# A change to a kernel

A Trainium2 kernel in raw Bass. Each change is traced through the code before it is run; then its result is given, and at the end why.

## The inputs

From the reference program:

~~~python
kernel_name = 'mk_vit_tower_cls_d2_tok_img1024_r4_7b53d7'
~~~

The reference program's inputs, by name, type and shape:

~~~text
x: float32 [16, 3, 96, 96]
cls_tok: float32 [1, 1, 256]
L0_tok_W: float32 [256, 768]
L0_tok_b: float32 [256]
L0_tok_cls_token: float32 [1, 1, 256]
L0_tok_pos_embedding: float32 [1, 37, 256]
L0_attn_x_r: float32 [256]
L0_attn_x_w: float32 [256]
L0_attn_x_k: float32 [256]
L0_attn_x_v: float32 [256]
L0_attn_x_a: float32 [256]
L0_attn_x_g: float32 [256]
L0_attn_k_k: float32 [256]
L0_attn_k_a: float32 [256]
L0_attn_r_k: float32 [16, 16]
L0_attn_W_r: float32 [256, 256]
L0_attn_W_k: float32 [256, 256]
L0_attn_W_v: float32 [256, 256]
L0_attn_W_o: float32 [256, 256]
L0_attn_w_lora_a: float32 [256, 64]
L0_attn_w_lora_b: float32 [64, 256]
L0_attn_w_lora_bias: float32 [256]
L0_attn_a_lora_a: float32 [256, 64]
L0_attn_a_lora_b: float32 [64, 256]
L0_attn_a_lora_bias: float32 [256]
L0_attn_g_lora_a: float32 [256, 128]
L0_attn_g_lora_b: float32 [128, 256]
L0_attn_g_lora_bias: float32 [256]
L0_attn_gn_weight: float32 [256]
L0_attn_gn_bias: float32 [256]
L0_ffn_ln1_g: float32 [256]
L0_ffn_ln1_b: float32 [256]
L0_ffn_w1: float32 [1024, 256]
L0_ffn_b1: float32 [1024]
L0_ffn_ln2_g: float32 [1024]
L0_ffn_ln2_b: float32 [1024]
L0_ffn_w2: float32 [256, 1024]
L0_ffn_b2: float32 [256]
L1_attn_Wq: float32 [256, 256]
L1_attn_Wk: float32 [256, 256]
L1_attn_Wv: float32 [256, 256]
L1_attn_Wo: float32 [256, 256]
L1_attn_bo: float32 [256]
L1_attn_adaptive_threshold: float32 []
L1_ffn_w_router: float32 [16, 256]
L1_ffn_gate_up_proj: float32 [16, 256, 1024]
L1_ffn_down_proj: float32 [16, 512, 256]
L1_ffn_w_gate: float32 [512, 256]
L1_ffn_w_up: float32 [512, 256]
L1_ffn_w_down: float32 [256, 512]
~~~

## The kernel

This version passes the check below. Parts that the changes do not touch are left out, as marked.

~~~python
from contextlib import ExitStack
import concourse.bass as bass
from concourse import mybir
P = 128
B = 16
T = 38
D = 256
NT = 5
NP = NT * P
NTOK = B * T
TPT = P // B
GT = 4
NH, HD = 16, 16
KD = D // P
KP = 768 // P
HID = 1024
KH = HID // P
NE, F = 16, 512
KF = F // P
KEEP = T // 2
C = 80
RING = 4
XTRA = -(-(NTOK // (C + 1)) // RING) * RING
TRASH = (NE + XTRA) * C
EPS = 1e-5
EXP_MINUS_HALF = 0.6065306597126334
NEG = -3.0e38
PA, PW, PB, PK, PV, PR = range(6)
NV = 6
HG = 8
CW = D // HG
ST = 2 * HD * HD
ROW = HG * NV * CW
F32 = mybir.dt.float32
I32 = mybir.dt.int32
ALU = mybir.AluOpType
ACT = mybir.ActivationFunctionType
X = mybir.AxisListType.X
MIX, LN1G, LN1B, B1, LN2G, LN2B, NPV = 0, 10, 12, 14, 22, 30, 38
C_E, C_VALID, C_TROW, C_K, C_HM, C_PADROW, NCST = 0, 16, 21, 26, 34, 42, 47
KK_, KA_, RK_, GNW, GNB = range(5)
class Link:
    def __init__(self, eng, sem):
        self.eng, self.sem, self.n = eng, sem, 0
    def __call__(self, ins):
        self.n += 1
        ins.then_inc(self.sem, 1)
        self.eng.wait_ge(self.sem, self.n)
def pipeline(eng, stages, count, unroll, peel):
    last = max(lag for _, lag in stages)
    assert peel % unroll == 0 and count % unroll == 0 and peel >= last
    for k in range(peel):
        for fn, lag in stages:
            if k >= lag:
                fn(k - lag, (k - lag) % unroll)
    with eng.Fori(peel // unroll, count // unroll) as i:
        for u in range(unroll):
            for fn, lag in stages:
                fn(i * unroll + (u - lag), (u - lag) % unroll)
    for k in range(count, count + last):
        for fn, lag in stages:
            if k - lag < count:
                fn(k - lag, (k - lag) % unroll)
def pipeline_rings(eng, stages, more):
    for k in range(RING):
        for fn, lag in stages:
            if k >= lag:
                fn(k - lag, k - lag)
    with eng.Fori(1, more + NE // RING) as i:
        for u in range(RING):
            for fn, lag in stages:
                fn(i * RING + (u - lag), (u - lag) % RING)
    for k in range(max(lag for _, lag in stages)):
        for fn, lag in stages:
            if k < lag:
                fn(more * RING + (NE + k - lag), (k - lag) % RING)
def scan_groups(j, group):
    for g in range(j * TPT // GT, min((j + 1) * TPT, T + GT - 1) // GT):
        group(g, min(GT, T - g * GT))
def build(nc, a, out):
    with ExitStack() as ctx:
        def sb(name, shape, dt=F32):
            return ctx.enter_context(nc.sbuf_tensor(name, shape, dt))
        def sem(name):
            return ctx.enter_context(nc.semaphore(name))
        def dram(name, shape):
            return nc.dram_tensor(name, shape, F32, kind="Internal").ap()
        psum = ctx.enter_context(nc.psum_tensor("psum", [P, 8 * 512], F32))
        def ps(bank, lo, hi, rows=P):
            return psum[0:rows, bank * 512 + lo:bank * 512 + hi]
        packed_dram = dram("packed_dram", [NP, ROW])
        o_dram = dram("o_dram", [NP, D])
        v_dram = dram("v_dram", [NP, D])
        xs_dram = dram("xs_dram", [TRASH + P, D])
        ys_dram = dram("ys_dram", [TRASH + P, D])
        ident, tri, ones = sb("ident", [P, P]), sb("tri", [P, P]), sb("ones", [P, P])
        neghalf = sb("neghalf", [P, NH])
        cst = sb("cst", [P, NCST])
# ... lines 99 to 123 left out
        r2 = sb("r2", [P, 10240])
        def carve(region, at, *shape):
            n = 1
            for s in shape:
                n *= s
            v = region[:, at:at + n]
            if len(shape) == 1:
                return v
            names = ["x", "y", "z", "w"][:len(shape)]
            return v.rearrange(f"p ({' '.join(names)}) -> p {' '.join(names)}",
                               **dict(zip(names, shape)))
# ... lines 135 to 153 left out
        hgT, sqT = carve(r2, 0, KH, NP), carve(r2, KH * NP, KH, NP)
        qT, kT = carve(r2, 0, KD, B * T), carve(r2, 1216, KD * B * T)
        qm = carve(r2, 2432, 2, 864)
        wk1, wk2 = carve(r2, 4160, 5, T), carve(r2, 4350, 5, T)
        ex, keep, pm = carve(r2, 4540, 2, 5, T), carve(r2, 4920, 2, 5, T), carve(r2, 5300, 2, 5, T)
# ... lines 159 to 202 left out
        LOADED = 16 * TPT
# ... lines 204 to 217 left out
        qm_zero, qm_ready, sc_mm, sc_ready, nb_ready, keep_ready, exp_ready, pm_ready, rinv_ready, pn_ready = [
            sem(n) for n in ("qm_zero", "qm_ready", "sc_mm", "sc_ready", "nb_ready", "keep_ready", "exp_ready",
                             "pm_ready", "rinv_ready", "pn_ready")]
# ... lines 221 to 237 left out
        SCAN_DVE, SCAN_POOL = 6, 3
        GROUPS = -(-T // GT)
        STEPS = [min(TPT, T - TPT * j) for j in range(NT)]
        sr_flat = sr[:].rearrange("p s u x -> p (s u x)")
        def tcol(t, v):
            return scan_in[:, bass.ds(t * (NV * CW) + v * CW, CW)].rearrange("p (h j) -> p h j", h=2)
        def along_i(v):
            return v.unsqueeze(2).broadcast_to([P, 2, HD, HD])
        def along_j(v):
            return v.unsqueeze(3).broadcast_to([P, 2, HD, HD])
        def s4(v):
            return v.rearrange("p (h i j) -> p h i j", h=2, i=HD)
        def wgu_src(e):
            return a["gate_up"][e].rearrange("(k p) n -> p k n", p=P)
        def wdn_src(e):
            return a["down"][e].rearrange("(k p) n -> p k n", p=P)
        block = ctx.enter_context(nc.Block())
        @block.sync
        def _(sp):
            def load_patches(j):
                lo, hi = max(2 * B, j * P), min(NTOK, (j + 1) * P)
                src = a["xT"][:, KP * (lo - 2 * B):KP * (hi - 2 * B)]
                sp.dma_start(xT[:, :, lo:hi], src.rearrange("p (k n) -> p k n", k=KP)).then_inc(l_x[j], 16)
            load_patches(0)
            sp.dma_start(tokw, a["tokw"].rearrange("p (k n) -> p k n", k=KP)).then_inc(l_emb, 16)
# ... lines 263 to 307 left out
            def fetch_o(j):
                steps = STEPS[j]
                sp.wait_ge(o_copied, -(-(j * TPT + steps) // GT) + 1)
                src = o_scan[:, j * TPT * CW:(j * TPT + steps) * CW].rearrange("p (t c) -> p t c", t=steps)
                sp.dma_start(o_dram[j * P:j * P + steps * B].rearrange("(t b) (h c) -> (b h) t c", b=B, h=HG), src)\
                  .then_inc(o_out, 16)
                sp.wait_ge(o_out, 16 * (j + 1))
                sp.wait_ge(xT_mm, j + 1)
                sp.dma_start(xn_tok[0:steps * B, j], o_dram[j * P:j * P + steps * B]).then_inc(o_loaded, 16)
            repack(0)
            for buf, first, end in ((xs_dram, 0, TRASH + P), (ys_dram, NE * C, TRASH + P)):
                for lo in range(first, end, P):
                    hi = min(lo + P, end)
                    sp.dma_start(buf[lo:hi], a["zero"][0:hi - lo]).then_inc(zero_out, 16)
            repack(1)
            repack(2)
# ... lines 324 to 331 left out
            def load_w(e, s):
                sp.dma_start(wgu[:, s], wgu_src(e)).then_inc(w_loaded[s], 16)
                sp.dma_start(wdn[:, s], wdn_src(e)).then_inc(w_loaded[s], 16)
# ... lines 335 to 341 left out
            def load_v(n, s):
                if not isinstance(n, int) or n >= 2:
                    sp.wait_ge(pv_mm, n - 1)
                sp.dma_start(vS[0:T, s], v_img[n]).then_inc(v_loaded[s], 16)
            pipeline(sp, [(load_v, 0)], B, 2, 2)
            sp.wait_ge(ctl_ready, 1)
            more = sp.value_load(ctl[0:1, NE + XTRA:NE + XTRA + 1], min_val=0, max_val=XTRA // RING)
            for j in range(NT):
                sp.wait_ge(xs_out[j], 16)
            def load_x(e, s):
                if not isinstance(e, int) or e >= RING:
                    sp.wait_ge(ex_mm, e - RING + 1)
                sp.dma_start(xsS[0:C, s], xs_dram[bass.ds(e * C, C)]).then_inc(x_loaded[s], 16)
            def load_next(e, s):
                if not isinstance(e, int) or e >= RING:
                    expert = sp.value_load(ctl[0:1, bass.ds(e, 1)], min_val=0, max_val=NE - 1)
                    sp.wait_ge(y_mm, e - RING + 1)
                    load_w(expert, s)
            def store_y(e, s):
                sp.wait_ge(ys_ready, e + 1)
                sp.dma_start(ys_dram[bass.ds(e * C, C)], ysS[0:C, s % 2]).then_inc(ys_out[s % 2], 16)
            pipeline_rings(sp, [(load_x, 0), (load_next, 0), (store_y, 3)], more)
            for j in range(NT):
                sp.wait_ge(res_ready, j + 1)
                n = min(P, NTOK - j * P)
                sp.dma_start(out[j * P:j * P + n], xn_tok[0:n, j]).then_inc(stored, 16)
            sp.wait_ge(stored, 16 * NT)
        @block.tensor
        def _(pe):
            mm = nc.tensor.matmul
            def layer(dst, lhs, rhs, chunks, inc=None):
                for k in range(chunks):
                    ins = mm(dst, lhs(k), rhs(k), start=(k == 0), stop=(k == chunks - 1))
                return ins
            def turn(s, j):
                pe.wait_ge(xn_ready, NT * s + j + 1)
                if NT * s + j >= 2:
                    pe.wait_ge(xT_ready, NT * s + j - 1)
                for k in range(KD):
                    ins = nc.tensor.transpose(ps(j % 2, 256 + k * P, 256 + (k + 1) * P),
                                              xn_tok[:, j, k * P:(k + 1) * P], ident[:])
                ins.then_inc(xT_mm, 1)
            pe.wait_ge(consts_set, 2)
            def abs_row_of(i, bank, k0, kn):
                pe.wait_ge(abs_sum, i + 1)
                for k in range(kn):
                    ins = mm(ps(bank, k * P, (k + 1) * P, 1), absum[:, k0 + k:k0 + k + 1], ident[:],
                             start=True, stop=True)
                ins.then_inc(abs_row, 1)
            def abs_to_all(i, bank):
                pe.wait_ge(abs_one, i + 1)
                mm(ps(bank, 0, 1), ones[0:1, :], tern[0:1, 3 * i:3 * i + 1], start=True, stop=True)\
                    .then_inc(abs_all, 1)
            pe.wait_ge(l_emb, 16 * 6)
            for j in range(NT):
                pe.wait_ge(l_x[j], 16)
                if j >= 2:
                    pe.wait_ge(h_ready, j - 1)
                dst = ps(j % 2, 0, D)
                for k in range(KP):
                    mm(dst, xT[:, k, j * P:(j + 1) * P], tokw[:, k], start=(k == 0), stop=False)
                mm(dst, selT[0:40, j * P:(j + 1) * P], table[0:40], start=False, stop=True).then_inc(emb_mm, 1)
            pe.wait_ge(l_cst, 32)
            pe.wait_ge(h_ready, NT)
            for j in range(NT):
                turn(0, j)
            def project(j):
                if j == 0:
                    pe.wait_ge(l_rw, 16 * 7)
                pe.wait_ge(mix_ready, j + 1)
                if j >= 2:
                    pe.wait_ge(k_packed, j - 1)
                    pe.wait_ge(rv_packed, j - 1)
                    pe.wait_ge(lora_ready, j - 1)
                m = mix[:, j % 2]
                layer(ps(2 + j % 2, 0, D), lambda k: m[:, 0, k], lambda k: w4[:, 0, k], KD)
                layer(ps(2 + j % 2, D, 2 * D), lambda k: m[:, 2, k], lambda k: w4[:, 1, k], KD)
                layer(ps(4 + j % 2, 0, D), lambda k: m[:, 3, k], lambda k: w4[:, 2, k], KD)
                layer(ps(4 + j % 2, D, D + P, 64), lambda k: lora_a[:, k, 0:64], lambda k: m[:, 1, k], KD)
                layer(ps(4 + j % 2, D + P, D + 2 * P, 64), lambda k: lora_a[:, k, 64:128], lambda k: m[:, 4, k], KD)\
                    .then_inc(proj_mm, 1)
            def lora_out(j):
                pe.wait_ge(lora_ready, j + 1)
                if j >= 2:
                    pe.wait_ge(a_ready, j - 1)
                ins = mm(ps(6 + j % 2, 0, D), lwT[0:65, j % 2], wlb[:], start=True, stop=True)
                if j < 2:
                    ins.then_inc(o_mm, 1)
                mm(ps(6 + j % 2, D, 2 * D), laT[0:65, j % 2], alb[:], start=True, stop=True).then_inc(z_mm, 1)
            def scan_out(j):
                def group(g, steps):
                    pe.wait_ge(scan_dve, g * (GT * SCAN_DVE) + (steps * SCAN_DVE + 2))
                    pe.wait_ge(o_copied, g + 1)
                    src = sr_flat[:, bass.ds((g - j * TPT // GT) * (GT * ST), steps * ST)]
                    src = src.rearrange("p (x j) -> p j x", j=HD)
                    for jj in range(HD):
                        ins = mm(ps(0, 0, steps * CW), ident[:], src[:, jj], start=(jj == 0), stop=(jj == HD - 1))
                    ins.then_inc(o_mm, 1)
                scan_groups(j, group)
            def gate_turn():
                for j in range(NT):
                    pe.wait_ge(rv_packed, j + 1)
                    pe.wait_ge(a_ready, NT)
                    pe.wait_ge(w_packed, NT)
                    if j >= 2:
                        pe.wait_ge(rT_ready, j - 1)
                    for k in range(KD):
                        ins = nc.tensor.transpose(ps(6 + j % 2, k * P, (k + 1) * P),
                                                  g_tok[:, j, k * P:(k + 1) * P], ident[:])
                    ins.then_inc(rT_mm, 1)
            def gate_hidden():
                pe.wait_ge(rT_ready, NT)
                pe.wait_ge(lora_ready, NT)
                for lo, hi in ((0, 512), (512, NP)):
                    ins = layer(psum[:, 4 * 512 + lo:4 * 512 + hi], lambda k: lora_a[:, k, P:2 * P],
                                lambda k: rT[:, k, lo:hi], KD)
                ins.then_inc(ga_mm, 1)
            def gate():
                pe.wait_ge(sg_ready, 1)
                pe.wait_ge(l_mid, 48)
                for j in range(NT):
                    if j >= 2:
                        pe.wait_ge(g_ready, j - 1)
                    mm(ps(6 + j % 2, 0, D), sgT[:, j * P:(j + 1) * P], glb[:], start=True, stop=False)
                    mm(ps(6 + j % 2, 0, D), ones[0:1, :], brow[0:1, 0], start=False, stop=True).then_inc(g_mm, 1)
            project(0)
            lora_out(0)
            project(1)
            lora_out(1)
            project(2)
            lora_out(2)
            scan_out(0)
            project(3)
            lora_out(3)
            scan_out(1)
            project(4)
            lora_out(4)
            scan_out(2)
            gate_turn()
            scan_out(3)
            gate_hidden()
            scan_out(4)
            pe.wait_ge(k_packed, NT)
            abs_row_of(0, 2, 0, KD)
            abs_to_all(0, 2)
            gate()
            for j in range(NT):
                pe.wait_ge(y_ready, j + 1)
                if j >= 2:
                    pe.wait_ge(yT_ready, j - 1)
                for k in range(KD):
                    ins = nc.tensor.transpose(ps(1 + j % 2, 256 + k * P, 256 + (k + 1) * P),
                                              xn_tok[:, j, k * P:(k + 1) * P], ident[:])
                ins.then_inc(yT_mm, 1)
                pe.wait_ge(yT_ready, j + 1)
                if j >= 2:
                    pe.wait_ge(h_ready, NT + j - 1)
                layer(ps(3 + j % 2, 0, D), lambda k: xnT[:, k, B + j * P:B + (j + 1) * P],
                      lambda k: w4[:, 3, k], KD).then_inc(wo_mm, 1)
            for j in range(NT):
                turn(1, j)
            pe.wait_ge(xT_ready, 2 * NT)
            pe.wait_ge(h_ready, 2 * NT)
            pe.wait_ge(tern_ready, 1)
            for m in range(KH):
                if m == 1:
                    pe.wait_ge(g_ready, NT)
                    abs_row_of(1, 6, KD, KH)
                if m == 2:
                    abs_to_all(1, 6)
                if m == 5:
                    pe.wait_ge(tern_ready, 2)
                    for c, col in ((0, LN2G), (1, LN2B)):
                        ins = layer(ps(6 + c, 0, D, 1), lambda k: pvec[:, col + k:col + k + 1],
                                    lambda k: w2t[:, k], KH)
                    ins.then_inc(rows2_mm, 1)
                if m == 6:
                    pe.wait_ge(rows2_set, 1)
                    for c in range(2):
                        ins = mm(ps(6, c * D, (c + 1) * D), ones[0:1, :], row2[0:1, c], start=True, stop=True)
                    ins.then_inc(bc2_mm, 1)
                if m >= 3:
                    pe.wait_ge(f1_ready, m - 2)
                base = 2 * (m % 3) * 512
                for lo, hi in ((0, 512), (512, NP)):
                    ins = layer(psum[:, base + lo:base + hi], lambda k: w1t[:, k, m * P:(m + 1) * P],
                                lambda k: xnT[:, k, B + lo:B + hi], KD)
                ins.then_inc(f1_mm, 1)
            pe.wait_ge(f1_ready, KH)
            pe.wait_ge(bc2_set, 1)
            pe.wait_ge(sqsum_ready, 1)
            for j in range(NT):
                if j >= 2:
                    pe.wait_ge(h_ready, 2 * NT + j - 1)
                layer(ps(6 + j % 2, 0, D + 1), lambda k: hgT[:, k, j * P:(j + 1) * P], lambda k: w2g[:, k], KH)
                mm(ps(6 + j % 2, 300, 301), sqT[:, 0, j * P:(j + 1) * P], ones[:, 0:1], start=True, stop=True)\
                    .then_inc(f2_mm, 1)
            for j in range(NT):
                turn(2, j)
            pe.wait_ge(xT_ready, 3 * NT)
            pe.wait_ge(h_ready, 3 * NT)
            for w in range(2):
                for m in range(KD):
                    base = 2 * (1 + w * KD + m if w * KD + m < 3 else 1) * 512
                    if w * KD + m == 3:
                        pe.wait_ge(q_ready, 1)
                    for lo, hi in ((0, 512), (512, NP)):
                        ins = layer(psum[:, base + lo:base + hi], lambda k: wat[:, w, k, m * P:(m + 1) * P],
                                    lambda k: xnT[:, k, B + lo:B + hi], KD)
                    ins.then_inc(q_mm, 1)
            for j in range(NT):
                if j >= 2:
                    pe.wait_ge(v_ready, j - 1)
                layer(ps(j % 2, 0, D), lambda k: xnT[:, k, B + j * P:B + (j + 1) * P],
                      lambda k: wat[:, 2, k], KD).then_inc(v_mm, 1)
            pe.wait_ge(q_ready, 4)
            pe.wait_ge(v_ready, NT)
            def plain(dst):
                mm(dst, ones[0:1, 0:64], ones[0:1, 0:1], start=True, stop=True)
            def scores(n, s):
                pe.wait_ge(qm_ready, n + 1)
                if not isinstance(n, int) or n >= 2:
                    pe.wait_ge(sc_ready, n - 1)
                for tile, parts in enumerate((
                        ((0, 0, 64),), ((128, 0, P),), ((256, 0, P), (384, 1, 64)), ((512, 1, P),), ((640, 1, P),))):
                    for i, (at, half, hi) in enumerate(parts):
                        ins = mm(ps(s, tile * T, (tile + 1) * T), qm[0:hi, s, at:at + P],
                                 kT[0:hi, bass.ds(n * T + half * (B * T), T)],
                                 start=(i == 0), stop=(i == len(parts) - 1))
                ins.then_inc(sc_mm, 1)
            def turn_probs(n, s):
                pe.wait_ge(pn_ready, n + 1)
                if not isinstance(n, int) or n >= 2:
                    pe.wait_ge(pt_ready, n - 1)
                plain(ps(2 + 2 * s, 0, 1, 64))
                for tile in range(5):
                    ins = nc.tensor.transpose(ps(2 + 2 * s, tile * P, (tile + 1) * P, T), pm[:, s, tile], ident[:])
                ins.then_inc(pt_mm, 1)
            def values(n, s):
                pe.wait_ge(pt_ready, n + 1)
                pe.wait_ge(v_loaded[s], (n - s) * 8 + 16)
                if not isinstance(n, int) or n >= 2:
                    pe.wait_ge(ot_ready, n - 1)
                plain(ps(6 + s, 0, 1, 64))
                for hh in range(NH):
                    ins = mm(ps(6 + s, hh * HD, (hh + 1) * HD, T), ptS[0:T, s, hh * T:(hh + 1) * T],
                             vS[0:T, s, hh * HD:(hh + 1) * HD], start=True, stop=True)
                ins.then_inc(pv_mm, 1)
            def turn_out(n, s):
                pe.wait_ge(pv_ready, n + 1)
                plain(ps(6 + s, 256, 257, 64))
                for k in range(KD):
                    ins = nc.tensor.transpose(ps(6 + s, 256 + k * T, 256 + (k + 1) * T),
                                              oS[0:T, s, k * P:(k + 1) * P], ident[0:T, 0:T])
                ins.then_inc(ot_mm, 1)
            pipeline(pe, [(scores, 0), (turn_probs, 2), (values, 3), (turn_out, 4)], B, 2, 4)
            pe.wait_ge(ot_ready, B)
            for j in range(NT):
                if j >= 2:
                    pe.wait_ge(h_ready, 3 * NT + j - 1)
                dst = ps(2 + j % 2, 0, D)
                for k in range(KD):
                    mm(dst, xnT[:, k, B + j * P:B + (j + 1) * P], wat[:, 3, k], start=(k == 0), stop=False)
                mm(dst, ones[0:1, :], brow[0:1, 2], start=False, stop=True).then_inc(ao_mm, 1)
            pe.wait_ge(l_late, 16 * 5)
            for j in range(NT):
                turn(3, j)
                pe.wait_ge(xT_ready, 3 * NT + j + 1)
                layer(ps(7, j * NE, (j + 1) * NE), lambda k: xnT[:, k, B + j * P:B + (j + 1) * P],
                      lambda k: wrt[:, k], KD).then_inc(lg_mm, 1)
            for f in range(KF):
                if f == 1:
                    pe.wait_ge(oh_ready, 1)
                    for j in range(NT):
                        dst = ps(3, j * NE, (j + 1) * NE)
                        for i in range(j):
                            mm(dst, ones[:], oh[:, i], start=(i == 0), stop=False)
                        mm(dst, tri[:], oh[:, j], start=(j == 0), stop=True)
                    layer(ps(3, NT * NE, (NT + 1) * NE), lambda k: ones[:], lambda k: oh[:, k], NT).then_inc(cnt_mm, 1)
                for u in range(2):
                    n = 2 * f + u
                    bnk = (4, 6)[u]
                    if n == 1:
                        pe.wait_ge(score_in, 1)
                    if f >= 1:
                        pe.wait_ge(sh_ready, f)
                    for lo, hi in ((0, 512), (512, NP)):
                        ins = layer(psum[:, bnk * 512 + lo:bnk * 512 + hi],
                                    lambda k: wsh[:, k, u * F + f * P:u * F + (f + 1) * P],
                                    lambda k: xnT[:, k, B + lo:B + hi], KD)
                    ins.then_inc(sh_mm, 1)
            pe.wait_ge(sh_ready, KF)
            def item_T(s, bnk=0):
                for k in range(KD):
                    ins = nc.tensor.transpose(ps(bnk, k * C, (k + 1) * C), xsS[0:C, s, k * P:(k + 1) * P],
                                              ident[0:C, 0:C])
                return ins
            def item_gu(s, u):
                for f in range(2 * KF):
                    ins = layer(ps(2 + 2 * u + f // KF, (f % KF) * C, (f % KF + 1) * C),
                                lambda k: wgu[:, s, k, f * P:(f + 1) * P], lambda k: xsT[:, s, k], KD)
                return ins
            def item_y(s, u):
                return layer(ps(6 + u, 0, D, C), lambda k: actE[:, u, k * C:(k + 1) * C],
                             lambda k: wdn[:, s, k], KF)
            def expert_T(e, s):
                pe.wait_ge(x_loaded[s], (e - s) * (16 // RING) + 16 if not isinstance(e, int) else 16 * (e // RING) + 16)
                if not isinstance(e, int) or e >= 2:
                    pe.wait_ge(ex_ready, e - 1)
                item_T(s, s % 2).then_inc(ex_mm, 1)
            def expert_gu(e, s):
                pe.wait_ge(ex_ready, e + 1)
                pe.wait_ge(w_loaded[s], (e - s) * (32 // RING) + 32 if not isinstance(e, int) else 32 * (e // RING) + 32)
                if not isinstance(e, int) or e >= 2:
                    pe.wait_ge(act_ready, e - 1)
                item_gu(s, s % 2).then_inc(gu_mm, 1)
            def expert_y(e, s):
                pe.wait_ge(act_ready, e + 1)
                if not isinstance(e, int) or e >= 2:
                    pe.wait_ge(ys_ready, e - 1)
                item_y(s, s % 2).then_inc(y_mm, 1)
            pe.wait_ge(ctl_ready, 1)
            more = pe.value_load(ctl[0:1, NE + XTRA:NE + XTRA + 1], min_val=0, max_val=XTRA // RING)
            pipeline_rings(pe, [(expert_T, 0), (expert_gu, 1), (expert_y, 2)], more)
            for j in range(NT):
                if j >= 2:
                    pe.wait_ge(ysum_ready, j - 1)
                layer(ps(4 + j % 2, 0, D), lambda k: shT[:, k, j * P:(j + 1) * P], lambda k: wsd[:, k], KF)\
                    .then_inc(sd_mm, 1)
        @block.scalar
        def _(act):
            fn = nc.scalar.activation
            step = Link(act, act_step)
            for j in range(NT):
                act.wait_ge(emb_mm, j + 1)
                fn(h_tok[:, j], ps(j % 2, 0, D), ACT.Copy).then_inc(h_ready, 1)
            def turned(s, j):
                act.wait_ge(xT_mm, NT * s + j + 1)
                src = ps(j % 2, 256, 512).rearrange("p (k n) -> p k n", k=KD)
                dst = xnT[:, :, B + j * P:B + (j + 1) * P]
                if s == 1:
                    fn(dst[:, 0], src[:, 0], ACT.Identity, scale=pvec[:, LN1G:LN1G + 1], bias=pvec[:, LN1B:LN1B + 1])
                    fn(dst[:, 1], src[:, 1], ACT.Identity, scale=pvec[:, LN1G + 1:LN1G + 2],
                       bias=pvec[:, LN1B + 1:LN1B + 2]).then_inc(xT_ready, 1)
                else:
                    fn(dst, src, ACT.Copy).then_inc(xT_ready, 1)
            for j in range(NT):
                turned(0, j)
            def lora(j):
                act.wait_ge(proj_mm, j + 1)
                if j >= 2:
                    act.wait_ge(z_mm, j - 1)
                step(fn(lwT[0:64, j % 2], ps(4 + j % 2, D, D + P, 64), ACT.Sigmoid, scale=2.0))
                ins = fn(laT[0:64, j % 2], ps(4 + j % 2, D + P, D + 2 * P, 64), ACT.Copy)
                if j == 0:
                    ins.then_inc(o_copied, 1)
                fn(lwT[0:64, j % 2], lwT[0:64, j % 2], ACT.Copy, scale=2.0, bias=-1.0).then_inc(lora_ready, 1)
                fn(g_tok[:, j], ps(2 + j % 2, 0, D), ACT.Copy)
                fn(pack[:, j, :, PR], ps(2 + j % 2, 0, D).rearrange("p (h c) -> p h c", h=HG), ACT.Copy)
                fn(pack[:, j, :, PV], ps(4 + j % 2, 0, D).rearrange("p (h c) -> p h c", h=HG), ACT.Copy)\
                    .then_inc(rv_packed, 1)
            def gates(j):
                act.wait_ge(z_mm, j + 1)
                if j >= 2:
                    act.wait_ge(k_packed, j - 1)
                if j >= 1:
                    act.wait_ge(w_packed, j)
                fn(a_tok[:, j % 2], ps(6 + j % 2, D, 2 * D), ACT.Sigmoid).then_inc(a_ready, 1)
                step(fn(w_tok, ps(6 + j % 2, 0, D), ACT.Sigmoid))
                fn(pack[:, j, :, PW], w_tok.rearrange("p (h c) -> p h c", h=HG), ACT.Copy, scale=EXP_MINUS_HALF)\
                    .then_inc(w_packed, 1)
            def square_k(j):
                act.wait_ge(kk_ready, j + 1)
                if j >= 1:
                    act.wait_ge(ss_ready, j)
                fn(sqk, kk, ACT.Square).then_inc(sq_ready, 1)
            def scan_copy(j, between=None):
                def group(g, steps):
                    act.wait_ge(o_mm, g + 3)
                    fn(o_scan[:, bass.ds(g * (GT * CW), steps * CW)], ps(0, 0, steps * CW), ACT.Copy)\
                        .then_inc(o_copied, 1)
                last = (j + 1) * TPT // GT - 1
                def copy(g, steps):
                    if between is not None and g == last:
                        square_k(between)
                    group(g, steps)
                scan_groups(j, copy)
            def gate_turned():
                for j in range(NT):
                    act.wait_ge(rT_mm, j + 1)
                    fn(rT[:, :, j * P:(j + 1) * P], ps(6 + j % 2, 0, 256).rearrange("p (k n) -> p k n", k=KD),
                       ACT.Copy).then_inc(rT_ready, 1)
            def gate_sigmoid():
                act.wait_ge(ga_mm, 1)
                fn(sgT, psum[:, 4 * 512:4 * 512 + NP], ACT.Sigmoid).then_inc(sg_ready, 1)
            def gate():
                for j in range(NT):
                    act.wait_ge(g_mm, j + 1)
                    fn(g_tok[:, j], ps(6 + j % 2, 0, D), ACT.Copy).then_inc(g_ready, 1)
            act.wait_ge(consts_set, 2)
            lora(0)
            gates(0)
            square_k(0)
            lora(1)
            gates(1)
            square_k(1)
            lora(2)
            gates(2)
            scan_copy(0, 2)
            lora(3)
            gates(3)
            scan_copy(1, 3)
            lora(4)
            gates(4)
            scan_copy(2, 4)
            gate_turned()
            scan_copy(3)
            gate_sigmoid()
            scan_copy(4)
            gate()
            for j in range(NT):
                act.wait_ge(cen_ready, j + 1)
                fn(gsq[:, j], xn_tok[:, j], ACT.Square).then_inc(gsq_ready, 1)
            act.wait_ge(gva_ready, NT)
            fn(grs[:], gva[:], ACT.Sqrt).then_inc(grs_ready, 1)
            for j in range(NT):
                act.wait_ge(yT_mm, j + 1)
                fn(xnT[:, :, B + j * P:B + (j + 1) * P],
                   ps(1 + j % 2, 256, 512).rearrange("p (k n) -> p k n", k=KD), ACT.Copy).then_inc(yT_ready, 1)
            for j in range(NT):
                turned(1, j)
            for m in range(KH):
                act.wait_ge(f1_mm, m + 1)
                base = 2 * (m % 3) * 512
                step(fn(hgT[:, m], psum[:, base:base + NP], ACT.Gelu, scale=tern[:, 1:2], bias=pvec[:, B1 + m:B1 + m + 1]))
                fn(sqT[:, m], hgT[:, m], ACT.Square).then_inc(f1_ready, 1)
            act.wait_ge(bc2_mm, 1)
            fn(bc2[:].rearrange("p r n -> p (r n)"), ps(6, 0, 2 * D), ACT.Copy).then_inc(bc2_set, 1)
            for j in range(NT):
                turned(2, j)
            for w in range(2):
                for m in range(KD):
                    base = 2 * (1 + w * KD + m if w * KD + m < 3 else 1) * 512
                    dst = qT[:, m] if w == 0 else kT[:, m * B * T:(m + 1) * B * T]
                    act.wait_ge(q_mm, w * KD + m + 1)
                    fn(dst.rearrange("p (b t) -> p b t", b=B),
                       psum[:, base:base + NTOK].rearrange("p (t b) -> p b t", b=B), ACT.Copy).then_inc(q_ready, 1)
            for j in range(NT):
                act.wait_ge(v_mm, j + 1)
                fn(g_tok[:, j], ps(j % 2, 0, D), ACT.Copy).then_inc(v_ready, 1)
            def copy_scores(n, s):
                act.wait_ge(sc_mm, n + 1)
                if not isinstance(n, int) or n >= 2:
                    act.wait_ge(keep_ready, n - 1)
                    act.wait_ge(exp_ready, n - 1)
                fn(scS[:, s].rearrange("p i k -> p (i k)"), ps(s, 0, 5 * T), ACT.Copy).then_inc(sc_ready, 1)
            def exps(n, s):
                act.wait_ge(nb_ready, n + 1)
                if not isinstance(n, int) or n >= 2:
                    act.wait_ge(pm_ready, n - 1)
                for tile in range(5):
                    ins = fn(ex[:, s, tile], scS[:, s, tile], ACT.Exp, scale=0.25,
                             bias=nb[:, s, tile:tile + 1])
                ins.then_inc(exp_ready, 1)
            def copy_probs(n, s):
                act.wait_ge(pt_mm, n + 1)
                if not isinstance(n, int) or n >= 2:
                    act.wait_ge(pv_mm, n - 1)
                fn(ptS[0:T, s, 0:NTOK], psum[0:T, (2 + 2 * s) * 512:(2 + 2 * s) * 512 + NTOK], ACT.Copy)\
                    .then_inc(pt_ready, 1)
            def copy_o(n, s):
                act.wait_ge(pv_mm, n + 1)
                if not isinstance(n, int) or n >= 2:
                    act.wait_ge(ot_mm, n - 1)
                fn(oS[0:T, s], ps(6 + s, 0, D, T), ACT.Copy).then_inc(pv_ready, 1)
            def copy_oT(n, s):
                act.wait_ge(ot_mm, n + 1)
                for k in range(KD):
                    flat = xnT[:].rearrange("p k n -> p (k n)")
                    dst = flat[:, bass.DynSlice(n + (B + k * (B + NP)), T, step=B)]
                    ins = fn(dst, ps(6 + s, 256 + k * T, 256 + (k + 1) * T), ACT.Copy)
                ins.then_inc(ot_ready, 1)
            pipeline(act, [(copy_scores, 0), (exps, 0), (copy_probs, 2), (copy_o, 3), (copy_oT, 4)], B, 2, 4)
            for j in range(NT):
                turned(3, j)
# ... lines 827 to 840 left out
            def item_xT(s, bnk=0):
                return fn(xsT[:, s], ps(bnk, 0, KD * C).rearrange("p (k n) -> p k n", k=KD), ACT.Copy)
            def expert_xT(e, s):
                act.wait_ge(ex_mm, e + 1)
                if not isinstance(e, int) or e >= RING:
                    act.wait_ge(gu_mm, e - RING + 1)
                item_xT(s, s % 2).then_inc(ex_ready, 1)
            def expert_silu(e, s):
                act.wait_ge(gu_mm, e + 1)
                if not isinstance(e, int) or e >= 2:
                    act.wait_ge(act_ready, e - 1)
                fn(sgE[:, s % 2], ps(2 + 2 * (s % 2), 0, KF * C), ACT.Silu).then_inc(silu_ready, 1)
            def expert_copy(e, s):
                act.wait_ge(y_mm, e + 1)
                if isinstance(e, int):
                    if e >= 2:
                        act.wait_ge(ys_out[s % 2], 16 * (e // 2))
                else:
                    act.wait_ge(ys_out[s % 2], (e - s % 2) * 8)
                fn(ysS[0:C, s % 2], ps(6 + s % 2, 0, D, C), ACT.Copy).then_inc(ys_ready, 1)
# ... lines 861 to 864 left out
        def _(dve):
            v = nc.vector
            step = Link(dve, dve_step)
            v.memset(ones[:], 1.0).then_inc(consts_set, 1)
            v.memset(xnT[:, :, 0:B], 0.0)
            v.memset(neghalf[:], -0.5)
# ... lines 871 to 874 left out
            def ternary(i, wt, k0, kn, bank):
                w, below, c = wt[:].rearrange("p k n -> p (k n)"), sr_flat[:, 0:HID * KD], 3 * i
                v.tensor_reduce(absum[:, k0:k0 + kn], wt[:], X, ALU.add, apply_absolute_value=True)\
                    .then_inc(abs_sum, 1)
                dve.wait_ge(abs_row, i + 1)
# ... lines 880 to 888 left out
            def ln_stats(s, j):
                dve.wait_ge(h_ready, NT * s + j + 1)
                step(v.bn_stats(stat[:, j], h_tok[:, j]))
                step(v.bn_aggr(mv[:, j], stat[:, j]))
                if s == 1:
                    v.tensor_scalar(ve[:, j:j + 1], mv[:, j, 1:2], 1.0 + EPS, EPS * EPS, ALU.mult, ALU.add)\
                        .then_inc(ve_ready, 1)
                else:
                    v.tensor_scalar(ve[:, j:j + 1], mv[:, j, 1:2], EPS, None, ALU.add).then_inc(ve_ready, 1)
            def ln_apply(s, j):
                dve.wait_ge(rstd_ready, NT * s + j + 1)
                v.tensor_scalar(xn_tok[:, j], h_tok[:, j], mv[:, j, 0:1], rstd[:, j:j + 1], ALU.subtract, ALU.mult)\
                    .then_inc(xn_ready, 1)
            def layernorm(s, before=None):
                for j in range(NT + 1):
                    if j < NT:
                        if before:
                            before(j)
                        ln_stats(s, j)
                    if j >= 1:
                        ln_apply(s, j - 1)
# ... lines 910 to 924 left out
            def hc(x):
                return x.rearrange("p (h c) -> p h c", h=HG)
            def hoc(x):
                return x.rearrange("p (h o c) -> p h o c", h=HG, o=2)
            def keys(j):
                psk = ps(2 + j % 2, D, 2 * D)
                dve.wait_ge(rv_packed, j + 1)
                v.tensor_tensor(kk, psk, rows[:, KK_], ALU.mult).then_inc(kk_ready, 1)
                dve.wait_ge(a_ready, j + 1)
                step(v.scalar_tensor_tensor(am, a_tok[:, j % 2], -1.0, rows[:, KA_], ALU.add, ALU.mult))
                v.scalar_tensor_tensor(pack[:, j, :, PK], hc(am), 1.0, hc(psk), ALU.add, ALU.mult)
            def keys_sum(j):
                dve.wait_ge(sq_ready, j + 1)
                step(v.tensor_reduce(ss[:], sqk.rearrange("p (h d) -> p h d", h=NH), X, ALU.add))
                v.tensor_scalar(ss[:], ss[:], 1e-24, None, ALU.max).then_inc(ss_ready, 1)
            def keys_norm(j):
                dve.wait_ge(rn_ready, j + 1)
                step(v.tensor_scalar(rn[:], rn[:], -1.0, None, ALU.mult))
                dst = pack[:, j, :, PA]
                step(v.tensor_tensor(dst.rearrange("p h (o c) -> p h o c", o=2), hoc(kk),
                                     rn[:].rearrange("p (h o) -> p h o", h=HG).unsqueeze(3).broadcast_to([P, HG, 2, HD]),
                                     ALU.mult))
                v.scalar_tensor_tensor(pack[:, j, :, PB], dst, -1.0, hc(a_tok[:, j % 2]), ALU.mult, ALU.mult)\
                    .then_inc(k_packed, 1)
            def scan(j):
# ... lines 950 to 952 left out
                def times_r(g, u):
                    dst = sr_flat[:, bass.ds((g - j * TPT // GT) * (GT * ST) + u * ST, ST)]
                    v.tensor_tensor(s4(dst), s4(state), along_i(tcol(g * GT + u, PR)), ALU.mult).then_inc(scan_dve, 1)
                def group(g, steps):
                    for u in range(steps):
                        t, at, now, lead = g * GT + u, g * (GT * SCAN_DVE), u * SCAN_DVE + 2, int(u == 0)
                        dve.wait_ge(scan_dve, at + (now - 1))
                        v.tensor_tensor(s4(prod), s4(state), along_i(tcol(t, PA)), ALU.mult).then_inc(scan_dve, 1)
                        v.tensor_tensor(kv[:, 0:256].rearrange("p (i j) -> p i j", i=HD),
                                        tcol(t, PV)[:, 0].unsqueeze(2).broadcast_to([P, HD, HD]),
                                        tcol(t, PK)[:, 0].unsqueeze(1).broadcast_to([P, HD, HD]), ALU.mult)\
                            .then_inc(scan_dve, 1)
                        dve.wait_ge(scan_dve, at + (now + lead))
                        v.tensor_reduce(sa[:], prod.rearrange("p (x j) -> p x j", j=HD), X, ALU.add)\
                            .then_inc(scan_dve, 1)
                        if u >= 1:
                            if u == 1:
                                dve.wait_ge(o_mm, g + 1)
                            times_r(g, u - 1)
                        dve.wait_ge(scan_dve, at + (now + 2 + lead))
                        v.tensor_tensor(s4(outer), along_j(sa[:].rearrange("p (h i) -> p h i", h=2)),
                                        along_i(tcol(t, PB)), ALU.mult).then_inc(scan_dve, 1)
                        dve.wait_ge(scan_dve, at + (now + 4))
                        dve.wait_ge(scan_pool, g * (GT * SCAN_POOL) + ((u + 1) * SCAN_POOL + 1))
                        v.tensor_tensor(state, outer, carried, ALU.add).then_inc(scan_dve, 1)
# ... lines 978 to 1015 left out
            def heads(x):
                return x.rearrange("p (h d) -> p h d", h=NH)
            def spread(x):
                return x.unsqueeze(2).broadcast_to([P, NH, HD])
# ... lines 1020 to 1038 left out
            def add_to_h(src):
                def add(j):
                    src_ap, s, n = src(j)
                    dve.wait_ge(s, n)
                    v.tensor_tensor(h_tok[:, j], h_tok[:, j], src_ap, ALU.add).then_inc(h_ready, 1)
                return add
# ... lines 1045 to 1061 left out
            def ffn_stats(j):
                dve.wait_ge(f2_mm, j + 1)
                b = 6 + j % 2
                v.tensor_scalar(fst[:, j, 0:1], ps(b, D, D + 1), -1.0 / HID, None, ALU.mult)
                step(v.tensor_scalar(fst[:, j, 1:2], ps(b, 300, 301), 1.0 / HID, EPS, ALU.mult, ALU.add))
                step(v.tensor_tensor(fst[:, j, 2:3], fst[:, j, 0:1], fst[:, j, 0:1], ALU.mult))
                v.tensor_tensor(fst[:, j, 3:4], fst[:, j, 1:2], fst[:, j, 2:3], ALU.subtract).then_inc(fv_ready, 1)
                step(v.scalar_tensor_tensor(xn_tok[:, j], bc2[:, 0], fst[:, j, 0:1], ps(b, 0, D), ALU.mult, ALU.add))
            def ffn_apply(j):
                dve.wait_ge(frs_ready, j + 1)
                step(v.tensor_tensor(fst[:, j, 5:6], fst[:, j, 4:5], tern[:, 4:5], ALU.mult))
                step(v.scalar_tensor_tensor(xn_tok[:, j], xn_tok[:, j], fst[:, j, 5:6], bc2[:, 1], ALU.mult, ALU.add))
                v.tensor_tensor(h_tok[:, j], h_tok[:, j], xn_tok[:, j], ALU.add).then_inc(h_ready, 1)
# ... lines 1075 to 1081 left out
            dve.wait_ge(f2_mm, NT)
            v.memset(qm, 0.0).then_inc(qm_zero, 1)
            step(v.tensor_scalar(thr[:], thr[:], 0.0, 1.0, ALU.max, ALU.min))
            step(v.tensor_scalar(thr[:], thr[:], 4.0, None, ALU.mult))
            step(v.tensor_scalar(thr5[:], cst[:, C_PADROW:C_PADROW + 5], thr[:], None, ALU.add))
            def plain():
                v.memset(cell[:, 0:1], 0.0)
            def first(n, k):
                return isinstance(n, int) and n < k
            def keep_mask(n, s):
                v.tensor_tensor(keep[:, s], scS[:, s], cthr[:, s].unsqueeze(2).broadcast_to([P, 5, T]), ALU.is_ge)\
                    .then_inc(keep_ready, 1)
            def sum_probs(n, s):
                dve.wait_ge(pm_ready, n + 1)
                v.tensor_reduce(rinv[:, s], pm[:, s], X, ALU.add).then_inc(sum_ready, 1)
            def invert_sums(n, s):
                dve.wait_ge(sum_ready, n + 1)
                v.reciprocal(rinv[:, s], rinv[:, s]).then_inc(rinv_ready, 1)
            def topk(n, s):
# ... lines 1101 to 1103 left out
                if first(n, 1):
                    plain()
                else:
                    done(0)
# ... lines 1108 to 1116 left out
                done(2)
                plain() if first(n, 1) else sum_probs(n - 1, 1 - s)
                for i in range(5):
                    ins = v.max(mx[:, s, i, 8:16], wk1[:, i])
                ins.then_inc(top_step, 1)
                done(3)
                plain() if first(n, 1) else invert_sums(n - 1, 1 - s)
                for i in range(5):
                    ins = v.match_replace(wk2[:, i], mx[:, s, i, 8:16], wk1[:, i], NEG)
                ins.then_inc(top_step, 1)
                done(4)
                plain()
                for i in range(5):
                    ins = v.max(mx[:, s, i, 16:24], wk2[:, i])
                ins.then_inc(top_step, 1)
                done(5)
                v.tensor_tensor(cthr[:, s], mx[:, s, :, KEEP - 1], thr5[:], ALU.max).then_inc(top_step, 1)
            pipeline(dve, [(topk, 0)], B, 2, 2)
            dve.wait_ge(top_step, 6 * B)
            keep_mask(B - 1, 1)
# ... lines 1137 to 1139 left out
            def wide(x, n=NE):
                return x.unsqueeze(2).broadcast_to([P, NT, n])
# ... lines 1142 to 1151 left out
            def shared_act(f):
                dve.wait_ge(sh_silu, f + 1)
                dve.wait_ge(sh_mm, 2 * f + 2)
                v.tensor_tensor(shT[:, f], gshT, psum[:, 6 * 512:6 * 512 + NP], ALU.mult).then_inc(sh_ready, 1)
# ... lines 1156 to 1162 left out
            for m in range(2, XTRA + 1):
                step(v.scalar_tensor_tensor(ex16[:, 0], cnt, float(C * m), ex16[:, 0], ALU.is_gt, ALU.add))
            step(v.tensor_tensor_scan(ex16[:, 1], ones[:, 0:NE], ex16[:, 0], 0.0, ALU.mult, ALU.add))
            step(v.tensor_tensor(ex16[:, 2], ex16[:, 1], ex16[:, 0], ALU.subtract))
            step(v.tensor_tensor(rt1[:], oh[:], ex16[:, 2].unsqueeze(1).broadcast_to([P, NT, NE]), ALU.mult))
# ... lines 1168 to 1189 left out
            def expert_act(e, s):
                dve.wait_ge(silu_ready, e + 1)
                if not isinstance(e, int) or e >= 2:
                    dve.wait_ge(y_mm, e - 1)
                v.tensor_tensor(actE[:, s % 2], sgE[:, s % 2], ps(3 + 2 * (s % 2), 0, KF * C), ALU.mult)\
                    .then_inc(act_ready, 1)
# ... lines 1196 to 1206 left out
        def _(pool):
# ... lines 1208 to 1210 left out
            def ln_pow(s, j):
                pool.wait_ge(ve_ready, NT * s + j + 1)
                g.tensor_tensor(rstd[:, j:j + 1], ve[:, j:j + 1], neghalf[:, 0:1], ALU.pow).then_inc(rstd_ready, 1)
            for j in range(NT):
                ln_pow(0, j)
            def key_pow(j):
                pool.wait_ge(ss_ready, j + 1)
                g.tensor_tensor(rn[:], ss[:], neghalf[:], ALU.pow).then_inc(rn_ready, 1)
            def rk(j):
                pool.wait_ge(k_packed, j + 1)
                pool.wait_ge(rv_packed, j + 1)
                dst = bonus[:, j].rearrange("p (h c) -> p h c", h=HG)
                g.tensor_tensor(dst, pack[:, j, :, PR], pack[:, j, :, PK], ALU.mult).then_inc(pool_step, 1)
                pool.wait_ge(pool_step, j + 1)
                g.tensor_tensor(bonus[:, j], bonus[:, j], rows[:, RK_], ALU.mult).then_inc(rk_ready, 1)
            def scan(j):
                pool.wait_ge(scan_loaded, LOADED + 16 * j)
                pool.wait_ge(scan_dve, 2)
                def group(g, steps):
                    for u in range(steps):
                        t, lead = g * GT + u, int(u == 0)
                        done = g * (GT * SCAN_POOL) + (u * SCAN_POOL + 1)
                        at, now = g * (GT * SCAN_DVE), u * SCAN_DVE + 2
                        pool.wait_ge(scan_pool, done)
                        nc.gpsimd.tensor_tensor(kv[:, 256:512].rearrange("p (i j) -> p i j", i=HD),
                                         tcol(t, PV)[:, 1].unsqueeze(2).broadcast_to([P, HD, HD]),
                                         tcol(t, PK)[:, 1].unsqueeze(1).broadcast_to([P, HD, HD]), ALU.mult)\
                            .then_inc(scan_pool, 1)
                        pool.wait_ge(scan_dve, at + (now - 1))
                        nc.gpsimd.tensor_tensor(s4(decayed), s4(state), along_i(tcol(t, PW)), ALU.mult)\
                            .then_inc(scan_pool, 1)
                        pool.wait_ge(scan_pool, done + 2)
                        pool.wait_ge(scan_dve, at + (now + 1 + lead))
                        nc.gpsimd.tensor_tensor(carried, decayed, kv, ALU.add).then_inc(scan_pool, 1)
                scan_groups(j, group)
# ... lines 1246 to 1279 left out
            def mask_q(n, s):
                if not isinstance(n, int) or n >= 2:
                    pool.wait_ge(sc_mm, n - 1)
                src = qT[:, :, bass.ds(n * T, T)].unsqueeze(2).broadcast_to([P, KD, HG, T])
                dst = qm[:, s].rearrange("p (k n) -> p k n", k=KD)[:, :, 0:HG * T]
                g.tensor_tensor(dst.rearrange("p k (h q) -> p k h q", h=HG), src, mask, ALU.mult)\
                    .then_inc(qm_ready, 1)
            def mask_p(n, s):
                pool.wait_ge(exp_ready, n + 1)
                pool.wait_ge(keep_ready, n + 1)
                if not isinstance(n, int) or n >= 2:
                    pool.wait_ge(pt_mm, n - 1)
                g.tensor_tensor(pm[:, s], ex[:, s], keep[:, s], ALU.mult).then_inc(pm_ready, 1)
            def norm_p(n, s):
                pool.wait_ge(rinv_ready, n + 1)
                g.tensor_tensor(pm[:, s], pm[:, s], rinv[:, s].unsqueeze(2).broadcast_to([P, 5, T]), ALU.mult)\
                    .then_inc(pn_ready, 1)
            def probs(n, s):
                mask_p(n, s)
                if not isinstance(n, int) or n + 2 < B:
                    mask_q(n + 2, s)
                norm_p(n, s)
            mask_q(0, 0)
            mask_q(1, 1)
            pipeline(pool, [(probs, 0)], B - 2, 2, 2)
            probs(B - 2, 0)
            probs(B - 1, 1)
# ... lines 1307 to 1312 left out
            for j in range(NT):
                g.indirect_dma_start(xs_dram, bass.IndirectOffsetOnAxis(slot[:, j:j + 1], 0), xs_tok[:, j], None)\
                    .then_inc(xs_out[j], 16)
            pool.wait_ge(ctl_ready, 1)
            more = pool.value_load(ctl[0:1, NE + XTRA:NE + XTRA + 1], min_val=0, max_val=XTRA // RING)
            for half in range(2):
                pool.wait_ge(ys_out[half], more * (8 * RING) + 8 * NE)
            g.tensor_tensor(cell[:, 1:2], neghalf[:, 0:1], neghalf[:, 0:1], ALU.add)
            for j in range(NT):
                g.indirect_dma_start(ygat[:, j], None, ys_dram, bass.IndirectOffsetOnAxis(slot[:, j:j + 1], 0))\
                    .then_inc(yg_loaded[j], 16)
def kernel(x, cls_tok, **w):
# ... lines 1325 to 1328 left out
    def chunks(m):
        k, n = m.shape
        return m.reshape(k // P, P, n).transpose(1, 0, 2).reshape(P, -1)
    def cols(v):
        return v.reshape(-1, P).T
# ... lines 1334 to 1352 left out
    arrays = {
# ... lines 1354 to 1361 left out
        "ident": np.eye(P, dtype=np.float32),
        "tri": np.triu(np.ones((P, P), np.float32), 1),
        "cst": cst,
        "zero": np.zeros((P, D), np.float32),
# ... lines 1366 to 1385 left out
    args = {n[3:]: nc.dram_tensor(n, m.shape, mb.dt.from_np(m.dtype), kind="ExternalInput").ap()
            for n, m in arrays.items()}
    out = nc.dram_tensor("out", [NTOK, D], F32, kind="ExternalOutput").ap()
# ... lines 1389 to 1392 left out
~~~

## The check

Each version is built for the chip and then run in the instruction-level simulator with its race detector on. The run must end, and the outputs must be finite and agree with the reference within bounds. A version can fail by a data race, a semaphore race, a deadlock, NaN or inf, wrong values, a read of memory that it has not written, or a refusal by the build. The simulator fills memory that was never written with NaN and refuses most reads of bytes that still belong to an earlier tile. The race detector takes semaphore waits and drains, with what follows from them, as order. Queue order serves between TensorE's matmuls and transposes, except in the row-tile case below; on another engine it does not order a compute instruction's write after an earlier compute instruction's read, whatever the distance. It also counts as data races, when nothing orders them, two engines on one PSUM bank and 32-partition quadrant, reads included; two matmuls from different row tiles of one tiling mode into one bank and quadrant; and two Pool instructions in which different Q7 cores both read or both write the same 16 partitions, the cores being counted from each operand's start partition. A wait on an engine's compute instruction covers its earlier compute instructions. Most reads of SBUF or PSUM bytes last written under another tensor's name are refused, padding included.

## Change 1, to the kernel above

~~~diff
--- before.py
+++ after.py
@@ -556,24 +556,22 @@
                       lambda k: wat[:, 2, k], KD).then_inc(v_mm, 1)
             pe.wait_ge(q_ready, 4)
             pe.wait_ge(v_ready, NT)
-            def plain(dst):
-                mm(dst, ones[0:1, 0:64], ones[0:1, 0:1], start=True, stop=True)
             def scores(n, s):
                 pe.wait_ge(qm_ready, n + 1)
                 if not isinstance(n, int) or n >= 2:
                     pe.wait_ge(sc_ready, n - 1)
                 for tile, parts in enumerate((
-                        ((0, 0, 64),), ((128, 0, P),), ((256, 0, P), (384, 1, 64)), ((512, 1, P),), ((640, 1, P),))):
-                    for i, (at, half, hi) in enumerate(parts):
-                        ins = mm(ps(s, tile * T, (tile + 1) * T), qm[0:hi, s, at:at + P],
-                                 kT[0:hi, bass.ds(n * T + half * (B * T), T)],
+                        ((0, 0, 0, 64),), ((128, 0, 0, P),), ((256, 0, 64, P), (384, 1, 0, 64)),
+                        ((512, 1, 0, P),), ((640, 1, 64, P),))):
+                    for i, (at, half, lo, hi) in enumerate(parts):
+                        ins = mm(ps(s, tile * T, (tile + 1) * T), qm[lo:hi, s, at:at + P],
+                                 kT[lo:hi, half * B * T + n * T:half * B * T + (n + 1) * T],
                                  start=(i == 0), stop=(i == len(parts) - 1))
                 ins.then_inc(sc_mm, 1)
             def turn_probs(n, s):
                 pe.wait_ge(pn_ready, n + 1)
                 if not isinstance(n, int) or n >= 2:
                     pe.wait_ge(pt_ready, n - 1)
-                plain(ps(2 + 2 * s, 0, 1, 64))
                 for tile in range(5):
                     ins = nc.tensor.transpose(ps(2 + 2 * s, tile * P, (tile + 1) * P, T), pm[:, s, tile], ident[:])
                 ins.then_inc(pt_mm, 1)
@@ -582,19 +580,20 @@
                 pe.wait_ge(v_loaded[s], (n - s) * 8 + 16)
                 if not isinstance(n, int) or n >= 2:
                     pe.wait_ge(ot_ready, n - 1)
-                plain(ps(6 + s, 0, 1, 64))
                 for hh in range(NH):
                     ins = mm(ps(6 + s, hh * HD, (hh + 1) * HD, T), ptS[0:T, s, hh * T:(hh + 1) * T],
                              vS[0:T, s, hh * HD:(hh + 1) * HD], start=True, stop=True)
                 ins.then_inc(pv_mm, 1)
             def turn_out(n, s):
                 pe.wait_ge(pv_ready, n + 1)
-                plain(ps(6 + s, 256, 257, 64))
                 for k in range(KD):
                     ins = nc.tensor.transpose(ps(6 + s, 256 + k * T, 256 + (k + 1) * T),
                                               oS[0:T, s, k * P:(k + 1) * P], ident[0:T, 0:T])
                 ins.then_inc(ot_mm, 1)
-            pipeline(pe, [(scores, 0), (turn_probs, 2), (values, 3), (turn_out, 4)], B, 2, 4)
+            for k in range(B + 4):
+                for fn, lag in ((scores, 0), (turn_probs, 2), (values, 3), (turn_out, 4)):
+                    if 0 <= k - lag < B:
+                        fn(k - lag, (k - lag) % 2)
             pe.wait_ge(ot_ready, B)
             for j in range(NT):
                 if j >= 2:
~~~

### Trace

1. The diff, hunk by hunk.
 - `plain`: the definition on PE is removed, with its dummy `mm` into one PSUM column.
 - `scores`: the part tuples gain a low row, so operands become `qm[lo:hi, s, at:at + P]` and `kT[lo:hi, ...]`. The output stays `ps(s, tile * T, (tile + 1) * T)`, banks 0 and 1. The `kT` slice is now static, which needs an integer `n`.
 - `turn_probs`: the `plain` into bank `2 + 2 * s` goes.
 - `values` and `turn_out`: the `plain` calls into bank `6 + s`, columns 0 and 256, go.
 - The PE `pipeline(...)` with `Fori` becomes a Python loop over `B + 4` = 20 trips with the same lags. Semaphores `qm_ready`, `sc_ready`, `sc_mm`, `pn_ready`, `pt_ready`, `v_loaded`, `ot_ready` and `pv_ready` keep their lines.

2. Unrolled loop: are stage order and wait values unchanged? Trip k=0 gives scores(0,0). k=2 gives scores(2,0), turn_probs(0,0). k=4 gives scores(4,0), turn_probs(2,0), values(1,1), turn_out(0,0). k=15 gives scores(15,1), turn_probs(13,1), values(12,0), turn_out(11,1). k=19 gives turn_out(15,1) alone. The old peel of 4, `Fori` from 2 to 8 by twos and tail give the same sequence. `pe.wait_ge(v_loaded[s], (n - s) * 8 + 16)` gives 16 at n=0, 32 at n=2, and 72 + 56 = 128 at n=15 (14·8+16), the eighth load of slot 1. For `scores`, `sc_ready` is waited at n-1, so n=2 waits 1 and n=15 waits 14. Each stage still increments once per image, so producers on the other engines see 16 increments. No deadlock arises here.

3. Does the static `kT` slice address the same bytes? `half * B * T + n * T` is half·608 + n·38. For n=15, half=1 this is 608+570=1178 to 1216, the last column of the carve `KD * B * T` = 1216. The old start was n·38 + half·608 with length 38. These agree.

4. Do the narrowed rows drop a nonzero product? `mask_q` writes columns 0 to `HG * T` = 304 of each 432-column half; the rest stays zero from `v.memset(qm, 0.0)`. Assuming the mask leaves head h its 16 rows 16h to 16h+15, columns at 256 hold head 6 from 256 to 265 and head 7 from 266 to 303, rows 96 to 127, and then zeros up to 383. Rows 64 to 128 cover them. Columns 640 to 767 lie at 208 to 335 of half 1: heads 5, 6 and 7, rows 80 to 127, again inside 64 to 128. Columns 384 to 511 hold 48 zeros and heads 0 to 2 of half 1, rows 0 to 47. The mask data itself is in a part not printed, but the old 64-row parts fit the same layout. The intended sums match.

5. Are the operands legal? Both `qm` and `kT` start at partition 64 in the new parts, each with 64 rows, and 64 is a permitted row start in the Trainium skill's TensorE page. The output has 128 partitions from 0. No refusal is visible. The bytes are written by Pool and, in the columns that stay zero, by VectorE's `v.memset(qm, 0.0)`, and by ACT before `pe.wait_ge(q_ready, 4)`; `qm_ready` covers `qm`.

6. Do the removed `plain` calls carry needed state? The following `mm` in `values` has `start=True, stop=True` for each of 16 heads, and transposes overwrite. `copy_probs` reads columns 0 to 607 on rows 0 to 37, written by five transposes covering 640 columns. `copy_o` reads 256 columns = 16 heads · 16; `copy_oT` reads 76 columns from 256, written by two transposes of 38. Nothing reads a byte only `plain` wrote. The waits sat outside `plain` and stay. Closed for these banks.

7. Which row tiles does `scores` now use? Trace scores(0,0), bank 0:
 - tile 0: rows 0 to 64, columns 0 to 38;
 - tile 1: rows 0 to 128, columns 38 to 76;
 - tile 2 part 0: `(256, 0, 64, P)`, rows 64 to 128, columns 76 to 114, start=True, stop=False;
 - tile 2 part 1: `(384, 1, 0, 64)`, rows 0 to 64, the same columns 76 to 114, start=False;
 - tile 3: rows 0 to 128, columns 114 to 152;
 - tile 4: rows 64 to 128, columns 152 to 190.
 In the old code every part began at row 0, so a full-height matmul and a 64-row one at row tile 0 met, never two distinct row tiles of the 64-row mode.

8. Does anything order the two parts of tile 2? Both have K=64 and M=128, one tiling mode; one sits at row 64, the other at row 0. Both write all four quadrants of bank 0, at the very same 38 columns, back to back. Between them stand no `wait_ge` and no increment: only the last `ins` gets `then_inc(sc_mm, 1)`. The Trainium skill's PSUM page says that different row tiles cannot access one bank at once and that software must synchronise them; two such writes into one bank × quadrant were measured to raise the collision error. The check gives PE queue order except across row tiles of one tiling mode in one bank and quadrant. So this pair is unordered, and being an accumulation into the same words it also overlaps in bytes.

9. Other pairs, briefly. Tile 0 (row tile 0) and tile 4 (row tile 64) in the same bank also have no wait between them, nor have tile 2 part 1 and tile 4; full-height matmuls stand between them. Across images, scores(2,0) in bank 0 waits `sc_ready` ≥ 1, an ACT copy that itself waited for `sc_mm`, so that pair is ordered. `values`, with rows 0 to 38, and `turn_out` start at partition 0, so they form no second row tile in bank `6 + s`.

10. Weighing: loop counts, addresses, sums and removed dummies give no fault. The tile 2 pair occurs at every image, from scores(0,0) on, and depends on no schedule. The forecast is a PSUM data race reported at those two matmuls, ahead of any comparison of values.

Verdict before the run: it fails with a data race (chance of passing: 4 in 100).

### Result

The version failed with a data race.

~~~text
PsumBankConflict: PSUM bank conflict (core 0): PE WRITE(psum) and the earlier PE WRITE(psum) both use PSUM bank 0, partitions 0-31, and nothing orders them: the earlier instruction is PE instruction #463 and engine PE is only synchronized with PE instructions through #462. PSUM collision: two Tensor Engine matmuls from different row tiles (stationary operands at SBUF partitions 0 and 64, tiling mode 64x128) write the same PSUM bank quadrant (partitions 0-127 and 0-127) without ordering. The PE array runs different row tiles of one tiling mode concurrently; on trn2 this is NRT error 1004 (PSUM_COLLISION) at 4 or more fp32 columns per matmul and silently wrong sums at 1-2 columns.
Prior Instruction I-1076 :  PE Matmult wait:S[qm_ready]>=1 out=[dt.float32@psum_set:[[4096, 128], [1, 38]]] in=[dt.float32@r2_set+1216:[[10240, 64], [1, 38]], dt.float32@r2_set+2432:[[10240, 64], [1, 128]]] start_tensor_calc=True stop_tensor_calc=True tile_size=(64, 128) tile_position=(0, 0) 
Current Instruction I-1078 :  PE Matmult out=[dt.float32@psum_set+76:[[4096, 128], [1, 38]]] in=[dt.float32@r2_set+656576:[[10240, 64], [1, 38]], dt.float32@r2_set+658048:[[10240, 64], [1, 128]]] start_tensor_calc=True stop_tensor_calc=False tile_size=(64, 128) tile_position=(64, 0) 
~~~

## Trying a fix

Steps 7 to 9 found this fault: `scores` mixes row tiles 0 and 64 in bank 0 unordered. The message names tile 0 (I-1076) and tile 2's first part (I-1078, PSUM column 76), ahead of step 8's pair. Both `lo` values of 64 must become 0.

~~~diff
--- before.py
+++ after.py
@@ -562,6 +562,6 @@
                     pe.wait_ge(sc_ready, n - 1)
                 for tile, parts in enumerate((
-                        ((0, 0, 0, 64),), ((128, 0, 0, P),), ((256, 0, 64, P), (384, 1, 0, 64)),
-                        ((512, 1, 0, P),), ((640, 1, 64, P),))):
+                        ((0, 0, 0, 64),), ((128, 0, 0, P),), ((256, 0, 0, P), (384, 1, 0, 64)),
+                        ((512, 1, 0, P),), ((640, 1, 0, P),))):
                     for i, (at, half, lo, hi) in enumerate(parts):
                         ins = mm(ps(s, tile * T, (tile + 1) * T), qm[lo:hi, s, at:at + P],
~~~

Every part of `scores` now starts at row 0, so no second row tile of the 64-row mode remains and queue order serves. The added rows 0 to 63 of `qm` and `kT` are those the passing kernel read, so the sums match it. The static `kT` slices, the unrolled loop and the removed `plain` calls stay. A fault hidden behind the first report is the remaining risk, and steps 2, 3 and 6 make it small. Chance of passing: 91 in 100.

The patched version passed the check.

The run confirms that no reported fault lies behind the first; the patched version was not run on a chip. It cures the fault, since only row tile 0 remains on the half-height matmuls. "Both `lo` values of 64 must become 0" is too strong: semaphore waits between the row tiles would also order them. The patch gives up the narrowing to rows 64–127, so `lo` is now always 0. The removed `plain` calls were tested only together with the rest.

## Why change 1 failed

The deciding rule is in the message and in the Trainium skill's PSUM page: different row tiles of one tiling mode must not write one bank and quadrant at once, and software must synchronise them. A matmul of full height between two of them is no such order for the checker.

Before the change, `qm[0:hi, s, at:at + P]` and `kT[0:hi, ...]` started every matmul at row 0, and this protected the lines.

A chip would be harmed: the PSUM page reports error 1004 at four or more columns, and here there are 38.

The trace in hindsight. Steps 7 and 8 decided it: two row tiles of one mode in one bank, unordered.

Step 10 is false in "reported at those two matmuls", meaning tile 2's parts. The message names tile 0 and tile 2's first part, a pair that step 9 omitted from its others. Tile 2's own pair is the same fault, unreported.

Step 2's "`Fori` from 2 to 8 by twos" is false: i runs 2 to 7, two images a trip, so six trips.

Step 4 rested on the unprinted mask, as it said, and the pass does not test it, because the patched version reads from row 0 again. The patched version keeps the static loop and the static `kT` slice and has no `plain` on PE, so together these are harmless to this check.

To carry over. When a change narrows matmul operands to start at another partition, list the row start of every matmul writing the same PSUM bank and quadrant, neighbours or not, and look for a semaphore wait or a drain that orders those that differ within one tiling mode.
